# A change to a kernel

A Trainium2 kernel in raw Bass. Each change is traced through the code before it is run; then its result is given, and at the end why.

## The inputs

From the reference program:

~~~python
kernel_name = 'mk_xattn_ffn_d1_seqx_r4_3e3110'
~~~

The reference program's inputs, by name, type and shape:

~~~text
x: float32 [1, 2048, 256]
ctx_1024: float32 [1, 1601, 256]
L0_xattn_Wq: float32 [256, 256]
L0_xattn_bq: float32 [256]
L0_xattn_Wk: float32 [256, 256]
L0_xattn_bk: float32 [256]
L0_xattn_Wv: float32 [256, 256]
L0_xattn_bv: float32 [256]
L0_xattn_Wo: float32 [256, 256]
L0_xattn_bo: float32 [256]
L0_ffn_W_in: float32 [256, 1024]
L0_ffn_b_in: float32 [1024]
L0_ffn_W_out: float32 [1024, 256]
L0_ffn_b_out: float32 [256]
~~~

## The kernel

This version passes the check below. Parts that the changes do not touch are left out, as marked.

~~~python
import concourse.bass as bass
from concourse import mybir
from contextlib import ExitStack
import numpy as np
T = 2048
TC = 1601
D = 256
FF = 1024
NA, NB = 128, 16
NS, NG, NJ = 64, 16, 4
NM = 32
TOPK = int(2 * np.log(T))
AF = TC // NB
def shape_tables():
    a, b = np.arange(NA), np.arange(NB)
    F = np.zeros((NA, NS, 2))
    for s in range(NS):
        F[:, s, 0] = np.cos(2 * np.pi * ((s * a) % NA) / NA)
        F[:, s, 1] = -np.sin(2 * np.pi * ((s * a) % NA) / NA)
    F[:, 0, 1] = 1.0 - 2.0 * (a % 2)
    U = np.zeros((NS, NM, NB, 2))
    V = np.zeros((NS, NM, NB, 2))
# ... lines 23 to 43 left out
    P = V * (sign / D)[:, :, None, None]
    UR, UI, W = np.zeros_like(U), np.zeros_like(U), np.zeros_like(V)
# ... lines 46 to 49 left out
    rows = [AF + 1 if x < TC - AF * NB else AF for x in range(NB)]
    ind = np.stack([F[0:rows[x]].sum(0) for x in range(NB)], 1)
    def by_row(x):
        return x.reshape(NG, NJ, NM, 32).transpose(1, 2, 0, 3).reshape(128, -1)
    out = {
# ... lines 55 to 62 left out
        "G": np.concatenate([np.tile(np.eye(NG), (NJ, 1)), np.zeros((64, NG))], 0),
# ... lines 64 to 75 left out
def build(nc, x, ctx_in, wqT, wkT, wvT, wo, winT, wout, cols, rows, tab, out, at):
    f32, bf16, f16 = mybir.dt.float32, mybir.dt.bfloat16, mybir.dt.float16
    ALU, ACT, AX = mybir.AluOpType, mybir.ActivationFunctionType, mybir.AxisListType
    MAGIC = 12582912.0
    TAKEN = -3.3e38
    NCONST = tab.shape[1]
    es = ExitStack()
    with es:
        SL = 4096
        arena = es.enter_context(nc.sbuf_tensor("arena", [128, 9 * SL], f32))
        def slot(n, cols=SL, skip=0):
            return arena[:, n * SL + skip:n * SL + skip + cols]
        xs = slot(0)
        cx = slot(1)
        xh = slot(2)
        xt = slot(3)
        BU = slot(4, 2048).rearrange("p (g c) -> p g c", g=NG)
        NM_ = slot(4, 2048, 2048).rearrange("p (g c) -> p g c", g=NG)
        BUT = slot(3, 2048).rearrange("p (g c) -> p g c", g=NG)
        MIX = slot(3, 2048, 2048).rearrange("p (g c) -> p g c", g=NG)
# ... lines 96 to 99 left out
        H = arena[:, 1 * SL:5 * SL].rearrange("p (f t) -> p f t", f=8)
# ... lines 101 to 105 left out
        def sb(name, shape, dt=f32):
            return es.enter_context(nc.sbuf_tensor(name, shape, dt))
        tabs = sb("tabs", [128, NCONST])
        def tb(name, p=128):
            return tabs[0:p, at[name][0]:at[name][1]]
        def tb3(name):
            return tb(name).rearrange("p (g c) -> p g c", g=NG)
        wqT_s, wkT_s, wvT_s, wo_s = (slot(6, 512, 512 * i).rearrange("p (h n) -> p h n", h=2) for i in range(4))
# ... lines 114 to 117 left out
        bvb = slot(6, 256, 2304).rearrange("p (h n) -> p h n", h=2)
        winq = sb("winq", [128, 2, FF], bf16)
        woutq = sb("woutq", [128, 8, D], f16)
        colv = sb("colv", [128, 14])
        rowv = sb("rowv", [128, 2 * D])
        scr = sb("scr", [128, 4, 1024])
        scr16 = scr[:].rearrange("p n c -> p (n c)").bitcast(mybir.dt.int16)\
                      .rearrange("p (n c two) -> p n c two", n=4, two=2)[:, :, :, 0]
# ... lines 126 to 129 left out
        pr2 = scr[:, 1, 0:512].rearrange("p (g c) -> p g c", g=NG)
        own = scr[0:NS, 1, 512:1024]
        ownq = scr[0:NS, 3, 256:768]
        ins = sb("ins", [NS, NM])
        sm = sb("sm", [128, 704])
        sq = [0]
        def small(n, p=128):
            sq[0] += n
            return sm[0:p, sq[0] - n:sq[0]]
# ... lines 139 to 144 left out
        ab, mean, ex, wn, eq, pre, gone = (small(16) for _ in range(7))
# ... lines 146 to 161 left out
        ps = es.enter_context(nc.psum_tensor("ps", [128, 8, 512], f32))
        def sem(name):
            return es.enter_context(nc.semaphore(name))
        names = ("ld_F ld_wqk ld_tab ld_wv ld_win ld_wout ld_col ld_row "
                 "pe dve_link act_link pool_const bu_ready xb_ready bt_zero x2b_ready nz_ready "
                 "xh_a xh_d qt_ready wqk_ready qc_ready bkb_ready qb_ready ownq_ready qbs_ready wvo_ready bvo_ready bvb_ready gram_a gram_d ab_ready own_ready "
                 "mean_ready cand_ready v16_ready ex_ready eq_ready wn_ready "
                 "w1_ready vh_ready mix_ready bt_ready w2_ready nm_ready os_a os_d tr_a x2_ready sd_ready "
                 "var_ready rs_ready y_a y_d yt_ready am_ready a1_ready ysc_ready winq_ready "
                 "wom_ready wg_ready rf_ready yu_ready yhi_ready yq_ready h_ready hm_ready ha_ready hsc_ready "
                 "yq_scale hhi_first hu_a hu_d hu_p nm_a nm_c hhi_ready hq_ready o_ready out_done ct_ready ones_ready rs2_ready pool_chain xt_a xt_d identb_ready").split()
        S = {n: sem(n) for n in names}
# ... lines 174 to 176 left out
        order = []
        order += [("HT", 0)] + [("CD", i) for i in range(8)] + [("GG", 0), ("SM", 0)]
        order += [("XD", i) for i in range(4)] + [("WVO", 0)] + [("XD", i) for i in range(4, 8)] + [("BVO", 0)] + [("QP", i) for i in range(8)]
        order += [("QB1", 0), ("GR", 0), ("GR", 1), ("QB2", 0), ("GR", 2), ("GR", 3), ("UU", 0), ("WB", 0), ("WB", 1)]
        order += [("VP", 0), ("IN", 0), ("VP", 1), ("ME", 0), ("TM", 0), ("VP", 2), ("BC", 0)]
        order += [("VP", 3), ("EQ", 0), ("VP", 4), ("W1", 0), ("W2", 0), ("VP", 5), ("VP", 6)]
        order += [("MX", 0), ("MX", 1), ("VP", 7)] + [("OO", i) for i in range(4)] + [("MX", 2), ("MX", 3)]
        order += [("OO", i) for i in range(4, 8)] + [("TR", 0), ("TR", 1)]
# ... lines 185 to 194 left out
        emptied = {
# ... lines 196 to 205 left out
            "BVO": lambda i: [(S["bvo_ready"], 1)],
            "UU": lambda i: [(S["ab_ready"], 1)],
            "VP": lambda i: [(S["vh_ready"], i + 1)],
            "IN": lambda i: [(S["own_ready"], 1)],
            "ME": lambda i: [(S["mean_ready"], 1)],
            "MX": lambda i: [(S["mix_ready"], i + 1)],
            "WG1": lambda i: [(S["wg_ready"], 1)],
            "WG2": lambda i: [(S["rf_ready"], 1)],
            "WB": lambda i: [(S["winq_ready"], i + 1)],
            "TM": lambda i: [(S["cand_ready"], 1)],
            "BC": lambda i: [(S["v16_ready"], 1)],
            "EQ": lambda i: [(S["wn_ready"], 1)],
            "W1": lambda i: [(S["w1_ready"], 1)],
# ... lines 219 to 230 left out
        ACT_SHARE = (2, 3, 3, 2)
        DVE_ROUNDS = (0, 1, 3, 7, 11)
        POOL_ROUNDS = (5, 9, 13)
        def piece(h, n):
            return h[:, n % 8, 1024 * (n // 8):1024 * (n // 8) + 1024]
        def rounded_by(n):
            by_dve, by_pool = sum(k <= n for k in DVE_ROUNDS), sum(k <= n for k in POOL_ROUNDS)
            if n in DVE_ROUNDS:
                return S["hu_d"], by_dve
            return (S["hu_p"], by_pool) if n in POOL_ROUNDS else (S["hu_a"], n + 1 - by_dve - by_pool)
        def bank(stage, i):
            return ps[:, nth[stage, i] % 8, :]
        def filled(eng, stage, i):
            eng.wait_ge(S["pe"], nth[stage, i] + 1)
        def take_bank(pe, stage, i):
            n = nth[stage, i]
            if n >= 8:
                prev, k = order[n - 8]
                for s, v in emptied[prev](k):
                    pe.wait_ge(s, v)
            return bank(stage, i)
        block = es.enter_context(nc.Block())
        @block.sync
        def _(sp):
            c3 = ctx_in[0, 0:AF * NB, :].rearrange("(a b) d -> a b d", b=NB)
            cs = cx.rearrange("p (b d) -> p b d", b=NB)
            sp.dma_start(tb("F"), tab[:, at["F"][0]:at["F"][1]]).then_inc(S["ld_F"], 16)
            sp.dma_start(cs[0:AF, 0:2, :], c3[:, 0:2, :]).then_inc(ld_ctx[0], 16)
            sp.dma_start(cs[AF:AF + 1, 0, :], ctx_in[0, AF * NB:TC, :]).then_inc(ld_ctx[4], 16)
            sp.dma_start(cs[0:AF, 2:4, :], c3[:, 2:4, :]).then_inc(ld_rest, 16)
            for i in range(1, 4):
                sp.dma_start(cs[0:AF, 4 * i:4 * i + 4, :], c3[:, 4 * i:4 * i + 4, :]).then_inc(ld_ctx[i], 16)
            sp.dma_start(colv[:], cols).then_inc(S["ld_col"], 16)
            x3 = x[0].rearrange("(a b) d -> a (b d)", b=NB)
            for i in range(4):
                sp.dma_start(xs[:, 1024 * i:1024 * i + 1024], x3[:, 1024 * i:1024 * i + 1024]).then_inc(ld_xs[i], 16)
                if i == 1:
                    for w_s, w in ((wqT_s, wqT), (wkT_s, wkT)):
                        sp.dma_start(w_s, w.rearrange("(h p) n -> p h n", p=128)).then_inc(S["ld_wqk"], 16)
            sp.dma_start(wvT_s, wvT.rearrange("(h p) n -> p h n", p=128)).then_inc(S["ld_wv"], 16)
            sp.dma_start(wo_s, wo.rearrange("(h p) n -> p h n", p=128)).then_inc(S["ld_wv"], 16)
            sp.dma_start(tabs[:, at["UT"][0]:NCONST], tab[:, at["UT"][0]:NCONST]).then_inc(S["ld_tab"], 16)
            sp.dma_start(rowv[:], rows[0:1, :].to_broadcast([128, 2 * D])).then_inc(S["ld_row"], 16)
            sp.dma_start(wraw[:, 0:2048].rearrange("p (f d) -> p f d", f=8),
                         winT.rearrange("(f p) d -> p f d", p=128)).then_inc(S["ld_win"], 16)
            sp.dma_start(wraw[:, 2048:4096].rearrange("p (f d) -> p f d", f=8),
                         wout.rearrange("(f p) d -> p f d", p=128)).then_inc(S["ld_wout"], 16)
            o3 = out[0].rearrange("(a b) d -> a (b d)", b=NB)
            for i in range(8):
                sp.wait_ge(S["o_ready"], i + 1)
                sp.dma_start(o3[:, 512 * i:512 * i + 512], xs[:, 512 * i:512 * i + 512]).then_inc(S["out_done"], 16)
            sp.wait_ge(S["out_done"], 8 * 16)
        def reciprocal_root(e, lo, hi, chain, first):
            r, n_, w = rs[:, lo:hi], nt[:, lo:hi], mv[:, lo:hi, 1]
            chain(first)
            chain(e.scalar_tensor_tensor(out=n_, in0=w, scalar=1e-5, in1=r, op0=ALU.add, op1=ALU.mult))
            chain(e.scalar_tensor_tensor(out=n_, in0=n_, scalar=-0.5, in1=r, op0=ALU.mult, op1=ALU.mult))
            chain(e.scalar_tensor_tensor(out=r, in0=n_, scalar=1.5, in1=r, op0=ALU.add, op1=ALU.mult))
            return e.scalar_tensor_tensor(out=nmr[:, lo:hi], in0=mv[:, lo:hi, 0], scalar=-1.0, in1=r,
                                          op0=ALU.mult, op1=ALU.mult)
        @block.gpsimd
        def _(pool):
            g = nc.gpsimd
            chained = [0]
            def chain(ins_):
                chained[0] += 1
                ins_.then_inc(S["pool_chain"], 1)
                pool.wait_ge(S["pool_chain"], chained[0])
            g.memset(ones[:], 1.0).then_inc(S["ones_ready"], 1)
            pool.wait_ge(S["ones_ready"], 1)
            g.memset(one, 1.0)
            g.memset(inv[:], 1.0 / 32767.0)
            g.memset(posM, MAGIC)
            g.memset(eps, 1e-5)
            g.memset(mhalf, -0.5)
            g.memset(BU, 0.0).then_inc(S["pool_const"], 1)
            g.memset(NM_, 0.0).then_inc(S["nz_ready"], 1)
            pool.wait_ge(S["nz_ready"], 1)
            pool.wait_ge(S["ld_tab"], 16)
            g.tensor_copy(identb[:], tb("I")).then_inc(S["identb_ready"], 1)
            pool.wait_ge(S["identb_ready"], 1)
            filled(pool, "QP", 7)
            g.memset(BUT, 0.0).then_inc(S["bt_zero"], 1)
            pool.wait_ge(S["bt_zero"], 1)
            pool.wait_ge(S["ld_row"], 16)
            pool.wait_ge(S["xh_a"], 2)
            pool.wait_ge(S["xh_d"], 2)
            x3 = xs.rearrange("p (b d) -> p b d", b=NB)
            g.tensor_tensor(x3, x3, rowv[:, 0:D].unsqueeze(1).to_broadcast([128, NB, D]), ALU.add).then_inc(S["xb_ready"], 1)
            pool.wait_ge(S["xb_ready"], 1)
            pool.wait_ge(S["var_ready"], 5)
            q = slice(8, 12)
            chain(g.tensor_scalar(ve, mv[:, q, 1], 1e-5, None, ALU.add))
# ... lines 324 to 328 left out
            chain(g.tensor_tensor(nmr[:, q], mv[:, q, 0], rs[:, q], ALU.mult))
            g.tensor_scalar(nmr[:, q], nmr[:, q], -1.0, None, ALU.mult).then_inc(S["rs2_ready"], 1)
            pool.wait_ge(S["rs2_ready"], 1)
            pool.wait_ge(S["yq_ready"], 4)
            g.tensor_tensor(x3, x3, rowv[:, D:2 * D].unsqueeze(1).to_broadcast([128, NB, D]), ALU.add).then_inc(S["x2b_ready"], 1)
            pool.wait_ge(S["hsc_ready"], 1)
            for n in POOL_ROUNDS:
                pool.wait_ge(S["hq_ready"], n - 3)
                g.tensor_scalar(scr[:, n % 4, :], piece(H, n), hsc, MAGIC, ALU.mult, ALU.add).then_inc(S["hu_p"], 1)
        def spectrum(h, q):
            return cx[:, h * 2048:(h + 1) * 2048].rearrange("p (b s r) -> p b s r", b=NB, r=2)[:, :, 16 * q:16 * q + 16]
        def spread(buf, h, bq):
            v = buf[:, h * 2048:(h + 1) * 2048].rearrange("p (s b r) -> p b s r", b=NB, r=2)
            return v[:, 4 * bq:4 * bq + 4]
        @block.scalar
        def _(act):
            a = nc.scalar
            linked = [0]
            def link(ins_):
                linked[0] += 1
                ins_.then_inc(S["act_link"], 1)
                act.wait_ge(S["act_link"], linked[0])
            act.wait_ge(S["pool_const"], 1)
            a.activation(warm[:, 0:1], one, ACT.Sqrt)
            for i in range(8):
                filled(act, "CD", i)
                a.copy(spread(ct, i % 2, i // 2), bank("CD", i).rearrange("p (b s r) -> p b s r", b=4, r=2)).then_inc(S["ct_ready"], 1)
            x3 = xs.rearrange("p (b d) -> p b d", b=NB)
            xh3 = xh.rearrange("p (b d) -> p b d", b=NB)
            y3 = yn.rearrange("p (b d) -> p b d", b=NB)
            def normalise_x(k):
                act.wait_ge(S["var_ready"], k + 1)
                a.activation(sd[:, 8 * k:8 * k + 8], mv[:, 8 * k:8 * k + 8, 1], ACT.Sqrt, bias=eps).then_inc(S["sd_ready"], 1)
                act.wait_ge(S["rs_ready"], k + 1)
                for b in range(8 * k + 4, 8 * k + 8):
                    ins_ = a.activation(xh3[:, b, :], x3[:, b, :], ACT.Identity, bias=nmr[:, b:b + 1], scale=rs[:, b:b + 1])
                ins_.then_inc(S["xh_a"], 1)
            normalise_x(0)
            filled(act, "GG", 0)
            a.copy(wqk[:].rearrange("p h n -> p (h n)"), bank("GG", 0)).then_inc(S["wqk_ready"], 1)
            filled(act, "SM", 0)
            link(a.copy(wqbk[:], bank("SM", 0)[:, 0:D]))
            link(a.copy(bqbk, bank("SM", 0)[:, D + 2:D + 3]))
            a.mul(bqk, bank("SM", 0)[:, D:D + 2], float(NA)).then_inc(S["qc_ready"], 1)
            normalise_x(1)
            for i in range(0, 8, 2):
                if i == 4:
                    filled(act, "WVO", 0)
                    a.copy(wvo[:].rearrange("p h n -> p (h n)"), bank("WVO", 0)).then_inc(S["wvo_ready"], 1)
                filled(act, "XD", i)
                a.copy(spread(xt, 0, i // 2), bank("XD", i).rearrange("p (b s r) -> p b s r", b=4, r=2)).then_inc(S["xt_a"], 1)
            filled(act, "BVO", 0)
            a.copy(bvo[:], bank("BVO", 0)[:, 0:D]).then_inc(S["bvo_ready"], 1)
            act.wait_ge(S["ld_tab"], 16)
            for j in range(NJ):
                q = slice(32 * j, 32 * j + 32)
                a.copy(BU[q, :, q], tb3("UT")[q]).then_inc(S["bu_ready"], 1)
            act.wait_ge(S["qc_ready"], 1)
            for i in range(8):
                h, c = i // 4, i % 4
# ... lines 389 to 391 left out
                if c == 0:
                    a.activation(dst[:, 0:32:2], src[:, 0:32:2], ACT.Identity, bias=bqk[:, h:h + 1])
                    a.copy(dst[:, 1:32:2], src[:, 1:32:2])
                    a.copy(dst[:, 32:512], src[:, 32:512]).then_inc(S["qt_ready"], 1)
                else:
                    a.copy(dst, src).then_inc(S["qt_ready"], 1)
            for i in range(4):
                filled(act, "GR", i)
                for j in (0, 1):
                    q = slice(32 * j, 32 * j + 32)
                    ins_ = a.copy(gram[q, 4 * i:4 * i + 4, :],
                                  bank("GR", i).rearrange("p (g c) -> p g c", g=4)[q, :, q])
                ins_.then_inc(S["gram_a"], 1)
            for i in range(2):
                filled(act, "WB", i)
                a.copy(winq[:, i, :], bank("WB", i).bitcast(bf16)).then_inc(S["winq_ready"], 1)
            act.wait_ge(S["bt_zero"], 1)
            for j in range(NJ):
                q = slice(32 * j, 32 * j + 32)
                a.copy(BUT[q, :, q], tb3("U")[q]).then_inc(S["bt_ready"], 1)
            a.activation(warm[:, 0:1], one, ACT.Exp)
            act.wait_ge(S["v16_ready"], 1)
            link(a.mul(negmx, v16[:, 0:1], -1.0))
            a.activation(exv[:, 0:TOPK], v16[:, 0:TOPK], ACT.Exp, bias=negmx, accum_out=zr)
            a.activation(ex, mean, ACT.Exp, bias=negmx).then_inc(S["ex_ready"], 1)
            def mixed(*units):
                for i in units:
                    filled(act, "MX", i)
                    a.copy(MIX[:, 4 * i:4 * i + 4, :].rearrange("p g c -> p (g c)"), bank("MX", i)).then_inc(S["mix_ready"], 1)
            def place(h):
                act.wait_ge(S["nm_c"], h + 1)
                gs = slice(8 * h, 8 * h + 8)
                for j in (0, 1):
                    q = slice(32 * j, 32 * j + 32)
                    ins_ = a.copy(NM_[q, gs, q], pr1[q, gs])
                ins_.then_inc(S["nm_a"], 1)
# ... lines 428 to 430 left out
            for i in range(0, 8, 2):
                if i == 4:
                    mixed(2, 3)
                filled(act, "OO", i)
                a.copy(spectrum(0, i // 2), bank("OO", i).rearrange("p (s b r) -> p b s r", b=NB, r=2)).then_inc(S["os_a"], 1)
            a.activation(warm[:, 0:1], one, ACT.Sqrt)
            def transposed(k):
                for i in (2 * k, 2 * k + 1):
                    filled(act, "TY", i)
                    a.copy(qt.rearrange("p (h t) -> p h t", h=2)[:, :, 256 * i:256 * i + 256],
                           bank("TY", i).rearrange("p (h t) -> p h t", h=2)).then_inc(S["yt_ready"], 1)
            def normalise(k):
                act.wait_ge(*(S["rs2_ready"], 1) if k == 2 else (S["rs_ready"], 4 if k == 3 else 3))
                for b in range(4 * k, 4 * k + ACT_SHARE[k]):
                    ins_ = a.activation(y3[:, b, :], x3[:, b, :], ACT.Identity, bias=nmr[:, b:b + 1], scale=rs[:, b:b + 1])
                ins_.then_inc(S["y_a"], 1)
            def turned(i):
                filled(act, "TR", i)
                a.copy(ct[:, 512 * i:512 * i + 512], bank("TR", i)).then_inc(S["tr_a"], 1)
            def deviation(lo, hi):
                act.wait_ge(S["var_ready"], hi + 2)
                a.activation(sd[:, 4 * lo:4 * hi], mv[:, 4 * lo:4 * hi, 1], ACT.Sqrt, bias=eps).then_inc(S["sd_ready"], 1)
            for i in range(8):
                turned(i)
# ... lines 455 to 480 left out
            def rounded(n):
                if n >= 4:
                    act.wait_ge(S["hq_ready"], n - 3)
                a.activation(scr[:, n % 4, :], piece(H, n),
                             ACT.Identity, bias=posM, scale=hsc).then_inc(S["hu_a"], 1)
            def high(n):
                if n == 0:
                    a.mul(piece(Hhi, 0)[:, 0:512], piece(H, 0)[:, 0:512], hrf[:, 0:1]).then_inc(S["hhi_first"], 1)
                    a.mul(piece(Hhi, 0)[:, 512:1024], piece(H, 0)[:, 512:1024], hrf[:, 0:1]).then_inc(S["hhi_ready"], 1)
                    return
                a.mul(piece(Hhi, n), piece(H, n), hrf[:, n % 8:n % 8 + 1]).then_inc(S["hhi_ready"], 1)
# ... lines 492 to 496 left out
        def _(dve):
            v = nc.vector
            linked = [0]
            def link(ins_):
                linked[0] += 1
                ins_.then_inc(S["dve_link"], 1)
                dve.wait_ge(S["dve_link"], linked[0])
            x3 = xs.rearrange("p (b d) -> p b d", b=NB)
            xh3 = xh.rearrange("p (b d) -> p b d", b=NB)
            def vproj(i):
                filled(dve, "VP", i)
                for k in range(2):
                    gg = 2 * i + k
                    ins_ = v.scalar_tensor_tensor(out=xh[:, 256 * gg:256 * gg + 256], in0=bvo[:],
                                                  scalar=tb("IND")[:, gg:gg + 1],
                                                  in1=bank("VP", i)[:, 256 * k:256 * k + 256],
                                                  op0=ALU.mult, op1=ALU.add)
                ins_.then_inc(S["vh_ready"], 1)
            def spread_bins(dst, src):
                return v.tensor_tensor(dst.rearrange("s (g b r) -> s g b r", g=NG, r=2),
                                       src[0:NS, 0:NM].rearrange("s (r b) -> s b r", r=2).unsqueeze(1).to_broadcast([NS, NG, NB, 2]),
                                       tb("G", NS).unsqueeze(2).unsqueeze(3).to_broadcast([NS, NG, NB, 2]), ALU.mult)
            def normalise_x(k):
                dve.wait_ge(S["sd_ready"], k + 1)
                reciprocal_root(v, 8 * k, 8 * k + 8, link, v.reciprocal(rs[:, 8 * k:8 * k + 8], sd[:, 8 * k:8 * k + 8])).then_inc(S["rs_ready"], 1)
                for b in range(8 * k, 8 * k + 4):
                    ins_ = v.tensor_scalar(xh3[:, b, :], x3[:, b, :], mv[:, b, 0:1], rs[:, b:b + 1], ALU.subtract, ALU.mult)
                ins_.then_inc(S["xh_d"], 1)
            dve.wait_ge(S["ld_col"], 16)
            v.tensor_copy(bkb, colv[:, 0:2].unsqueeze(2).to_broadcast([128, 2, 128])).then_inc(S["bkb_ready"], 1)
            v.tensor_copy(bvb, colv[:, 4:6].unsqueeze(2).to_broadcast([128, 2, 128])).then_inc(S["bvb_ready"], 1)
            def statistics_x(*chunks):
                for i in chunks:
                    dve.wait_ge(ld_xs[i], 16)
                    for b in range(4 * i, 4 * i + 4):
                        ins_ = v.bn_stats(st[:, b, :], x3[:, b, :])
                    if i % 2:
                        link(ins_)
                        for b in range(4 * i - 4, 4 * i + 4):
                            ins_ = v.bn_aggr(mv[:, b, :], st[:, b, :])
                        ins_.then_inc(S["var_ready"], 1)
# ... lines 538 to 552 left out
            link(ins_)
            v.tensor_scalar(qb, qb, bqbk, None, ALU.add).then_inc(S["qb_ready"], 1)
            dve.wait_ge(S["ld_win"], 16)
            win3 = wraw[:, 0:2048].rearrange("p (f d) -> p f d", f=8)
# ... lines 557 to 566 left out
            link(v.tensor_scalar(wom, wom, 1e-8, None, ALU.max))
            v.tensor_reduce(wg, wom, AX.X, ALU.max).then_inc(S["wom_ready"], 1)
            link(v.reciprocal(ss2, wom))
            link(v.tensor_scalar(ss2, ss2, 127.0, None, ALU.mult))
            def quantise_out(f):
                link(v.tensor_scalar(wtmp, wou3[:, f, :], ss2[:, f:f + 1], MAGIC, ALU.mult, ALU.add))
                link(v.tensor_scalar(woutq[:, f, :], wtmp, MAGIC, None, ALU.subtract))
            dve.wait_ge(S["ld_tab"], 16)
            filled(dve, "QB1", 0)
            spread_bins(ownq, bank("QB1", 0)).then_inc(S["ownq_ready"], 1)
            for i in range(4):
                if i == 2:
                    filled(dve, "QB2", 0)
                    link(v.tensor_tensor(pr1, bank("QB2", 0).rearrange("p (g c) -> p g c", g=NG), tb3("U"), ALU.mult))
                    link(v.tensor_reduce(qbs, pr1, AX.X, ALU.add))
                    v.tensor_tensor(qbs, qbs, tb("INDF"), ALU.mult).then_inc(S["qbs_ready"], 1)
                filled(dve, "GR", i)
                for j in (2, 3):
                    q = slice(32 * j, 32 * j + 32)
                    ins_ = v.tensor_copy(gram[q, 4 * i:4 * i + 4, :],
                                         bank("GR", i).rearrange("p (g c) -> p g c", g=4)[q, :, q])
                ins_.then_inc(S["gram_d"], 1)
                for f in range(2 * i, 2 * i + 2):
                    quantise_out(f)
            filled(dve, "UU", 0)
            link(v.tensor_tensor(pr1, bank("UU", 0).rearrange("p (g c) -> p g c", g=NG), tb3("U"), ALU.mult))
            link(v.tensor_reduce(ab, pr1, AX.X, ALU.add))
            dve.wait_ge(S["qbs_ready"], 1)
            link(v.tensor_tensor(ab, ab, qbs, ALU.add))
            v.tensor_tensor(pr2, tb3("P"), ab.unsqueeze(2).to_broadcast([128, NG, 32]), ALU.mult)\
             .then_inc(S["ab_ready"], 1)
            dve.wait_ge(S["bvo_ready"], 1)
            vproj(0)
            filled(dve, "IN", 0)
            link(v.tensor_tensor(own.rearrange("s (g c) -> s g c", g=NG), bank("IN", 0)[0:NS, :].rearrange("s (g c) -> s g c", g=NG),
                                 tb("G", NS).unsqueeze(2).to_broadcast([NS, NG, NM]), ALU.mult))
            v.tensor_reduce(ins[:], own.rearrange("s (g c) -> s c g", g=NG), AX.X, ALU.add).then_inc(S["own_ready"], 1)
            vproj(1)
            filled(dve, "ME", 0)
            v.tensor_copy(mean, bank("ME", 0)[:, 0:NB]).then_inc(S["mean_ready"], 1)
            filled(dve, "TM", 0)
            tm = bank("TM", 0)[0:NB, 0:128]
            link(v.max(m16[:, 0:8], tm))
            link(v.match_replace(left, m16[:, 0:8], tm, TAKEN))
            link(v.max(m16[:, 8:16], left))
            v.tensor_tensor(cand.rearrange("p (k i) -> p k i", k=NB), m16.unsqueeze(1).to_broadcast([NB, NB, NB]),
                            tb("DK", NB).rearrange("p (k i) -> p k i", k=NB), ALU.mult).then_inc(S["cand_ready"], 1)
            vproj(2)
            filled(dve, "BC", 0)
            bc = bank("BC", 0)[:, 0:256]
            link(v.max(v16[:, 0:8], bc))
            link(v.match_replace(left2, v16[:, 0:8], bc, TAKEN))
            v.max(v16[:, 8:16], left2).then_inc(S["v16_ready"], 1)
            dve.wait_ge(S["v16_ready"], 1)
            last_v = v16[:, TOPK - 1:TOPK]
            link(v.tensor_scalar(eq, mean, last_v, None, ALU.is_equal))
            v.reduce_sum(eqrow, eq, AX.X).then_inc(S["eq_ready"], 1)
            link(v.tensor_scalar(eqv[:, 0:TOPK], v16[:, 0:TOPK], last_v, None, ALU.is_equal))
            link(v.reduce_sum(neq, eqv[:, 0:TOPK], AX.X))
# ... lines 626 to 633 left out
            filled(dve, "W1", 0)
            spread_bins(own, bank("W1", 0)).then_inc(S["w1_ready"], 1)
            vproj(3)
            filled(dve, "W2", 0)
            w2 = bank("W2", 0).rearrange("p (g c) -> p g c", g=NG)
            for h in range(2):
                gs = slice(8 * h, 8 * h + 8)
                v.tensor_tensor(pr1[:, gs], w2[:, gs], tb3("UR")[:, gs], ALU.mult)
                v.tensor_tensor(pr2[:, gs], w2[:, gs], tb3("UI")[:, gs], ALU.mult).then_inc(S["w2_ready"], 1)
                dve.wait_ge(S["w2_ready"], h + 1)
                v.tensor_reduce(r1[:, gs], pr1[:, gs], AX.X, ALU.add)
                link(v.tensor_reduce(r2[:, gs], pr2[:, gs], AX.X, ALU.add))
                v.tensor_tensor(pr1[:, gs], tb3("V")[:, gs], r1[:, gs].unsqueeze(2).to_broadcast([128, 8, 32]), ALU.mult)
                link(v.tensor_tensor(pr2[:, gs], tb3("W")[:, gs], r2[:, gs].unsqueeze(2).to_broadcast([128, 8, 32]), ALU.mult))
                v.tensor_tensor(pr1[:, gs], pr1[:, gs], pr2[:, gs], ALU.add).then_inc(S["nm_c"], 1)
                dve.wait_ge(S["nm_c"], h + 1)
                for j in (2, 3):
# ... lines 651 to 658 left out
                    vproj(7)
            for i in range(1, 8, 2):
                filled(dve, "OO", i)
                v.tensor_copy(spectrum(1, i // 2), bank("OO", i).rearrange("p (s b r) -> p b s r", b=NB, r=2)).then_inc(S["os_d"], 1)
            dve.wait_ge(S["xb_ready"], 1)
            y3 = yn.rearrange("p (b d) -> p b d", b=NB)
            def statistics(k):
                for i in (2 * k, 2 * k + 1):
                    filled(dve, "IV", i)
                    v.tensor_tensor(xs[:, 512 * i:512 * i + 512], bank("IV", i), xs[:, 512 * i:512 * i + 512], ALU.add)\
                     .then_inc(S["x2_ready"], 1)
                    dve.wait_ge(S["x2_ready"], i + 1)
                    for b in (2 * i, 2 * i + 1):
                        ins_ = v.bn_stats(st[:, b, :], x3[:, b, :])
                link(ins_)
                for b in range(4 * k, 4 * k + 4):
                    ins_ = v.bn_aggr(mv[:, b, :], st[:, b, :])
                ins_.then_inc(S["var_ready"], 1)
            def roots(lo, hi, n):
                dve.wait_ge(S["sd_ready"], n)
                reciprocal_root(v, 4 * lo, 4 * hi, link, v.reciprocal(rs[:, 4 * lo:4 * hi], sd[:, 4 * lo:4 * hi]))\
                    .then_inc(S["rs_ready"], 1)
                dve.wait_ge(S["rs_ready"], n)
            def normalise(k):
                for b in range(4 * k + ACT_SHARE[k], 4 * k + 4):
                    ins_ = v.tensor_scalar(y3[:, b, :], x3[:, b, :], mv[:, b, 0:1], rs[:, b:b + 1], ALU.subtract, ALU.mult)
                ins_.then_inc(S["y_d"], 1)
            def largest(k):
                dve.wait_ge(S["y_a"], k + 1)
                dve.wait_ge(S["y_d"], k + 1)
                return v.tensor_reduce(ym[:, k:k + 1], y3[:, 4 * k:4 * k + 4, :].rearrange("p b d -> p (b d)"), AX.X,
                                       ALU.max, apply_absolute_value=True)
# ... lines 691 to 714 left out
            def y_round(c):
                v.tensor_scalar(scr[:, c, :].rearrange("p (h t) -> p h t", h=2), yt3[:, :, 512 * c:512 * c + 512],
                                ysc, MAGIC, ALU.mult, ALU.add).then_inc(S["yu_ready"], 1)
            def y_low(c):
                dve.wait_ge(S["yu_ready"], c + 1)
                v.tensor_tensor(ylo[:, :, 512 * c:512 * c + 512], scr16[:, c, :].rearrange("p (h t) -> p h t", h=2),
                                yhi[:, :, 512 * c:512 * c + 512], ALU.subtract).then_inc(S["yq_ready"], 1)
# ... lines 722 to 752 left out
            def rounded(n):
                if n >= 4:
                    dve.wait_ge(S["hq_ready"], n - 3)
                v.tensor_scalar(scr[:, n % 4, :], piece(H, n), hsc, MAGIC, ALU.mult, ALU.add).then_inc(S["hu_d"], 1)
            def low(n):
                f = n % 8
                dve.wait_ge(S["hhi_ready"], n + 1)
                dve.wait_ge(*rounded_by(n))
                part = (Hlo5 if f < 4 else Hlo8)[:, f % 4, 1024 * (n // 8):1024 * (n // 8) + 1024]
                v.scalar_tensor_tensor(out=part, in0=scr16[:, n % 4, :], scalar=rf[:, f:f + 1], in1=piece(Hhi, n),
                                       op0=ALU.mult, op1=ALU.subtract).then_inc(S["hq_ready"], 1)
            def final(i):
                filled(dve, "M2", i)
                v.scalar_tensor_tensor(out=xs[:, 512 * i:512 * i + 512], in0=bank("M2", i), scalar=sc2,
                                       in1=xs[:, 512 * i:512 * i + 512], op0=ALU.mult, op1=ALU.add)\
                 .then_inc(S["o_ready"], 1)
# ... lines 769 to 781 left out
        def _(pe):
            t = nc.tensor
            F = tb("F")
            def done(ins_):
                ins_.then_inc(S["pe"], 1)
            def keep_clock(i, n):
                o = take_bank(pe, "HT", i)
                for _ in range(n):
                    last = t.matmul(o[:, 0:256], ones[:].bitcast(bf16)[:, 0:128], ones[:].bitcast(bf16), start=True, stop=True)
                done(last)
# ... lines 792 to 827 left out
            def vproj(i):
                o = take_bank(pe, "VP", i)
                for m in range(2):
                    for k in range(2):
                        c0 = 2048 * k + 128 * (2 * i + m)
                        last = t.matmul(o[:, 256 * m:256 * m + 256], ct[:, c0:c0 + 128], wvo[:, k, :],
                                        start=(k == 0), stop=(k == 1))
                done(last)
# ... lines 836 to 874 left out
            def gramian(i):
                pe.wait_ge(S["qt_ready"], 5 + i)
                o = take_bank(pe, "GR", i)
                for m in range(4):
                    g = 4 * i + m
                    for k in range(2):
                        c0 = 2048 * k + 128 * g
                        last = t.matmul(o[:, 128 * m:128 * m + 128], ct[:, c0:c0 + 128], qt[:, c0:c0 + 128],
                                        start=(k == 0), stop=(k == 1))
                done(last)
            def second_step(i):
                pe.wait_ge(S["gram_a"], i + 1)
                pe.wait_ge(S["gram_d"], i + 1)
                for g in range(4 * i, 4 * i + 4):
                    last = t.matmul(bank("UU", 0)[:, 32 * g:32 * g + 32], BU[:, g, :], gram[:, g, :], start=True, stop=True)
                return last
            pe.wait_ge(S["ct_ready"], 8)
            gramian(0)
            gramian(1)
            pe.wait_ge(S["ownq_ready"], 1)
            o = take_bank(pe, "QB2", 0)
            done(t.matmul(o, tb("JT", NS), ownq, start=True, stop=True))
            pe.wait_ge(S["bu_ready"], NJ)
            take_bank(pe, "UU", 0)
            second_step(0)
# ... lines 900 to 905 left out
            for h in range(2):
# ... lines 907 to 909 left out
                done(last)
            pe.wait_ge(S["wvo_ready"], 1)
            vproj(0)
            pe.wait_ge(S["ab_ready"], 1)
            o = take_bank(pe, "IN", 0)
            done(t.matmul(o[0:NS, :], tb("J"), pr2.rearrange("p g c -> p (g c)"), start=True, stop=True))
            vproj(1)
            pe.wait_ge(S["own_ready"], 1)
            o = take_bank(pe, "ME", 0)
            for r in range(2):
                last = t.matmul(o[:, 0:NB], tb("FR", NS)[:, 128 * r:128 * r + 128], ins[:, r:NM:2],
                                start=(r == 0), stop=(r == 1))
            done(last)
            pe.wait_ge(S["mean_ready"], 1)
            o = take_bank(pe, "TM", 0)
            done(t.transpose(o[0:NB, 0:128], mean, tb("I")))
            vproj(2)
            pe.wait_ge(S["cand_ready"], 1)
            o = take_bank(pe, "BC", 0)
            done(t.matmul(o[:, 0:256], ones[0:NB, :], cand, start=True, stop=True))
            vproj(3)
            pe.wait_ge(S["eq_ready"], 1)
            o = take_bank(pe, "EQ", 0)
            done(t.matmul(o[:, 0:1], tb("L"), eqrow, start=True, stop=True))
# ... lines 934 to 944 left out
            def mix(*units):
                for i in units:
                    pe.wait_ge(S["nm_ready"], i // 2 + 1)
                    pe.wait_ge(S["nm_a"], i // 2 + 1)
                    o = take_bank(pe, "MX", i)
                    for m in range(4):
                        g = 4 * i + m
                        last = t.matmul(o[:, 128 * m:128 * m + 128], BUT[:, g, :], NM_[:, g, :], start=True, stop=True)
                    done(last)
            def attend(*units):
                for i in units:
                    q, h = i // 2, i % 2
                    pe.wait_ge(S["vh_ready"], 2 * q + 2)
                    pe.wait_ge(S["mix_ready"], q + 1)
                    o = take_bank(pe, "OO", i)
                    for m in range(4):
                        g = 4 * q + m
                        last = t.matmul(o[:, 128 * m:128 * m + 128], xh[:, 256 * g + 128 * h:256 * g + 128 * h + 128], MIX[:, g, :],
                                        start=True, stop=True)
                    done(last)
            def turn(i):
                o = take_bank(pe, "TR", i)
                for m in range(2):
                    for h in range(2):
                        c0 = 2048 * h + 128 * (2 * i + m)
                        last = t.transpose(o[:, 256 * m + 128 * h:256 * m + 128 * h + 128], cx[:, c0:c0 + 128], tb("I"))
                done(last)
            def inverse(i):
                pe.wait_ge(S["tr_a"], i + 1)
                done(t.matmul(take_bank(pe, "IV", i), tb("FT"), ct[:, 512 * i:512 * i + 512], start=True, stop=True))
# ... lines 975 to 1042 left out
            def product(o, k, part, c, f, start=False, stop=False):
                t0 = 128 * (8 * c + k)
                return t.matmul(o[k // 2][:, 256 * (k % 2):256 * (k % 2) + 256], part[:, t0:t0 + 128], woutq[:, f, :],
                                start=start, stop=stop)
            for c in range(2):
                o = [take_bank(pe, "M2", 4 * c + k) for k in range(4)]
                def high_products(f):
                    if c == 0 and f == 0:
                        pe.wait_ge(S["hhi_first"], 1)
                    else:
                        pe.wait_ge(S["hhi_ready"], 8 * c + f + 1)
                    for k in range(8):
                        if c == 0 and f == 0 and k == 4:
                            pe.wait_ge(S["hhi_ready"], 1)
                        product(o, k, Hhi[:, f], c, f, start=(f == 0 and k % 2 == 0))
                def low_products(f):
                    pe.wait_ge(S["hq_ready"], 8 * c + f + 1)
                    for k in range(8):
                        product(o, k, (Hlo5 if f < 4 else Hlo8)[:, f % 4], c, f)
# ... lines 1062 to 1073 left out
def kernel(x, ctx_1024, L0_xattn_Wq, L0_xattn_bq, L0_xattn_Wk, L0_xattn_bk, L0_xattn_Wv, L0_xattn_bv,
           L0_xattn_Wo, L0_xattn_bo, L0_ffn_W_in, L0_ffn_b_in, L0_ffn_W_out, L0_ffn_b_out):
    import concourse.bacc as bacc
    from concourse.bass_utils import run_bass_kernel_spmd
    def cols(v):
        return np.asarray(v).reshape(-1, 128).T
    tab, at = shape_tables()
    arrays = {
        "x": x, "ctx_in": ctx_1024, "wqT": np.asarray(L0_xattn_Wq).T, "wkT": np.asarray(L0_xattn_Wk).T,
        "wvT": np.asarray(L0_xattn_Wv).T,
        "wo": L0_xattn_Wo, "winT": np.asarray(L0_ffn_W_in).T, "wout": L0_ffn_W_out,
        "cols": np.concatenate([cols(L0_xattn_bk), cols(L0_xattn_bq), cols(L0_xattn_bv), cols(L0_ffn_b_in)], 1),
        "rows": np.concatenate([np.asarray(L0_xattn_bo), np.asarray(L0_ffn_b_out)])[None],
        "tab": tab,
    }
    arrays = {k: np.ascontiguousarray(v) for k, v in arrays.items()}
    nc = bacc.Bacc("TRN2", target_bir_lowering=False, num_devices=1)
    aps = {k: nc.dram_tensor(k + "_dram", v.shape, mybir.dt.from_np(v.dtype), kind="ExternalInput").ap()
           for k, v in arrays.items()}
    out = nc.dram_tensor("out_dram", (1, T, D), mybir.dt.float32, kind="ExternalOutput").ap()
# ... lines 1094 to 1097 left out
~~~

## The check

Each version is built for the chip and then run in the instruction-level simulator with its race detector on. The run must end, and the outputs must be finite and agree with the reference within bounds. A version can fail by a data race, a semaphore race, a deadlock, NaN or inf, wrong values, a read of memory that it has not written, or a refusal by the build. The simulator fills memory that was never written with NaN and refuses most reads of bytes that still belong to an earlier tile.

## Change 1, to the kernel above

~~~diff
--- before.py
+++ after.py
@@ -118,8 +118,8 @@
         bvb = slot(6, 256, 2304).rearrange("p (h n) -> p h n", h=2)
         winq = sb("winq", [128, 2, FF], bf16)
         woutq = sb("woutq", [128, 8, D], f16)
-        colv = sb("colv", [128, 14])
-        rowv = sb("rowv", [128, 2 * D])
+        colv = sb("colv", [128, 16])
+        rowv = sb("rowv", [128, D])
         scr = sb("scr", [128, 4, 1024])
         scr16 = scr[:].rearrange("p n c -> p (n c)").bitcast(mybir.dt.int16)\
                       .rearrange("p (n c two) -> p n c two", n=4, two=2)[:, :, :, 0]
@@ -131,6 +131,8 @@
         own = scr[0:NS, 1, 512:1024]
         ownq = scr[0:NS, 3, 256:768]
         ins = sb("ins", [NS, NM])
+        tms = sb("tms", [NB, 128])
+        abx = sb("abx", [128, NG * 65])
         sm = sb("sm", [128, 704])
         sq = [0]
         def small(n, p=128):
@@ -163,8 +165,8 @@
         def sem(name):
             return es.enter_context(nc.semaphore(name))
         names = ("ld_F ld_wqk ld_tab ld_wv ld_win ld_wout ld_col ld_row "
-                 "pe dve_link act_link pool_const bu_ready xb_ready bt_zero x2b_ready nz_ready "
-                 "xh_a xh_d qt_ready wqk_ready qc_ready bkb_ready qb_ready ownq_ready qbs_ready wvo_ready bvo_ready bvb_ready gram_a gram_d ab_ready own_ready "
+                 "pe dve_link act_link pool_const bu_ready z_a z_d bt_zero x2b_ready nz_ready "
+                 "xh_a xh_d qt_ready wqk_ready qc_ready bkb_ready qb_ready ownq_ready qbs_ready wvo_ready bvo_ready bvb_ready gram_a gram_d abx_zero tm_ready ab_ready ins_ready "
                  "mean_ready cand_ready v16_ready ex_ready eq_ready wn_ready "
                  "w1_ready vh_ready mix_ready bt_ready w2_ready nm_ready os_a os_d tr_a x2_ready sd_ready "
                  "var_ready rs_ready y_a y_d yt_ready am_ready a1_ready ysc_ready winq_ready "
@@ -178,7 +180,7 @@
         order += [("HT", 0)] + [("CD", i) for i in range(8)] + [("GG", 0), ("SM", 0)]
         order += [("XD", i) for i in range(4)] + [("WVO", 0)] + [("XD", i) for i in range(4, 8)] + [("BVO", 0)] + [("QP", i) for i in range(8)]
         order += [("QB1", 0), ("GR", 0), ("GR", 1), ("QB2", 0), ("GR", 2), ("GR", 3), ("UU", 0), ("WB", 0), ("WB", 1)]
-        order += [("VP", 0), ("IN", 0), ("VP", 1), ("ME", 0), ("TM", 0), ("VP", 2), ("BC", 0)]
+        order += [("VP", 0), ("IN", 0), ("VP", 1), ("TM", 0), ("ME", 0), ("VP", 2), ("BC", 0)]
         order += [("VP", 3), ("EQ", 0), ("VP", 4), ("W1", 0), ("W2", 0), ("VP", 5), ("VP", 6)]
         order += [("MX", 0), ("MX", 1), ("VP", 7)] + [("OO", i) for i in range(4)] + [("MX", 2), ("MX", 3)]
         order += [("OO", i) for i in range(4, 8)] + [("TR", 0), ("TR", 1)]
@@ -206,13 +208,13 @@
             "BVO": lambda i: [(S["bvo_ready"], 1)],
             "UU": lambda i: [(S["ab_ready"], 1)],
             "VP": lambda i: [(S["vh_ready"], i + 1)],
-            "IN": lambda i: [(S["own_ready"], 1)],
+            "IN": lambda i: [(S["ins_ready"], 1)],
             "ME": lambda i: [(S["mean_ready"], 1)],
             "MX": lambda i: [(S["mix_ready"], i + 1)],
             "WG1": lambda i: [(S["wg_ready"], 1)],
             "WG2": lambda i: [(S["rf_ready"], 1)],
             "WB": lambda i: [(S["winq_ready"], i + 1)],
-            "TM": lambda i: [(S["cand_ready"], 1)],
+            "TM": lambda i: [(S["cand_ready"], 1), (S["tm_ready"], 1)],
             "BC": lambda i: [(S["v16_ready"], 1)],
             "EQ": lambda i: [(S["wn_ready"], 1)],
             "W1": lambda i: [(S["w1_ready"], 1)],
@@ -270,7 +272,7 @@
             sp.dma_start(wvT_s, wvT.rearrange("(h p) n -> p h n", p=128)).then_inc(S["ld_wv"], 16)
             sp.dma_start(wo_s, wo.rearrange("(h p) n -> p h n", p=128)).then_inc(S["ld_wv"], 16)
             sp.dma_start(tabs[:, at["UT"][0]:NCONST], tab[:, at["UT"][0]:NCONST]).then_inc(S["ld_tab"], 16)
-            sp.dma_start(rowv[:], rows[0:1, :].to_broadcast([128, 2 * D])).then_inc(S["ld_row"], 16)
+            sp.dma_start(rowv[:], rows[0:1, :].to_broadcast([128, D])).then_inc(S["ld_row"], 16)
             sp.dma_start(wraw[:, 0:2048].rearrange("p (f d) -> p f d", f=8),
                          winT.rearrange("(f p) d -> p f d", p=128)).then_inc(S["ld_win"], 16)
             sp.dma_start(wraw[:, 2048:4096].rearrange("p (f d) -> p f d", f=8),
@@ -309,15 +311,11 @@
             pool.wait_ge(S["ld_tab"], 16)
             g.tensor_copy(identb[:], tb("I")).then_inc(S["identb_ready"], 1)
             pool.wait_ge(S["identb_ready"], 1)
+            g.memset(abx[:], 0.0).then_inc(S["abx_zero"], 1)
             filled(pool, "QP", 7)
             g.memset(BUT, 0.0).then_inc(S["bt_zero"], 1)
             pool.wait_ge(S["bt_zero"], 1)
-            pool.wait_ge(S["ld_row"], 16)
-            pool.wait_ge(S["xh_a"], 2)
-            pool.wait_ge(S["xh_d"], 2)
             x3 = xs.rearrange("p (b d) -> p b d", b=NB)
-            g.tensor_tensor(x3, x3, rowv[:, 0:D].unsqueeze(1).to_broadcast([128, NB, D]), ALU.add).then_inc(S["xb_ready"], 1)
-            pool.wait_ge(S["xb_ready"], 1)
             pool.wait_ge(S["var_ready"], 5)
             q = slice(8, 12)
             chain(g.tensor_scalar(ve, mv[:, q, 1], 1e-5, None, ALU.add))
@@ -329,14 +327,17 @@
             chain(g.tensor_tensor(nmr[:, q], mv[:, q, 0], rs[:, q], ALU.mult))
             g.tensor_scalar(nmr[:, q], nmr[:, q], -1.0, None, ALU.mult).then_inc(S["rs2_ready"], 1)
             pool.wait_ge(S["rs2_ready"], 1)
+            pool.wait_ge(S["ld_row"], 16)
             pool.wait_ge(S["yq_ready"], 4)
-            g.tensor_tensor(x3, x3, rowv[:, D:2 * D].unsqueeze(1).to_broadcast([128, NB, D]), ALU.add).then_inc(S["x2b_ready"], 1)
+            g.tensor_tensor(x3, x3, rowv[:].unsqueeze(1).to_broadcast([128, NB, D]), ALU.add).then_inc(S["x2b_ready"], 1)
             pool.wait_ge(S["hsc_ready"], 1)
             for n in POOL_ROUNDS:
                 pool.wait_ge(S["hq_ready"], n - 3)
                 g.tensor_scalar(scr[:, n % 4, :], piece(H, n), hsc, MAGIC, ALU.mult, ALU.add).then_inc(S["hu_p"], 1)
         def spectrum(h, q):
             return cx[:, h * 2048:(h + 1) * 2048].rearrange("p (b s r) -> p b s r", b=NB, r=2)[:, :, 16 * q:16 * q + 16]
+        def constant_bin(h):
+            return cx[:, h * 2048:(h + 1) * 2048:128]
         def spread(buf, h, bq):
             v = buf[:, h * 2048:(h + 1) * 2048].rearrange("p (s b r) -> p b s r", b=NB, r=2)
             return v[:, 4 * bq:4 * bq + 4]
@@ -410,6 +411,9 @@
                 q = slice(32 * j, 32 * j + 32)
                 a.copy(BUT[q, :, q], tb3("U")[q]).then_inc(S["bt_ready"], 1)
             a.activation(warm[:, 0:1], one, ACT.Exp)
+            filled(act, "TM", 0)
+            a.copy(tms[:], bank("TM", 0)[0:NB, 0:128]).then_inc(S["tm_ready"], 1)
+            act.wait_ge(S["mean_ready"], 1)
             act.wait_ge(S["v16_ready"], 1)
             link(a.mul(negmx, v16[:, 0:1], -1.0))
             a.activation(exv[:, 0:TOPK], v16[:, 0:TOPK], ACT.Exp, bias=negmx, accum_out=zr)
@@ -432,7 +436,12 @@
                 if i == 4:
                     mixed(2, 3)
                 filled(act, "OO", i)
-                a.copy(spectrum(0, i // 2), bank("OO", i).rearrange("p (s b r) -> p b s r", b=NB, r=2)).then_inc(S["os_a"], 1)
+                ins_ = a.copy(spectrum(0, i // 2), bank("OO", i).rearrange("p (s b r) -> p b s r", b=NB, r=2))
+                if i == 0:
+                    ins_.then_inc(S["z_a"], 1)
+                    act.wait_ge(S["z_a"], 1)
+                    ins_ = a.activation(constant_bin(0), constant_bin(0), ACT.Identity, bias=colv[:, 14:15])
+                ins_.then_inc(S["os_a"], 1)
             a.activation(warm[:, 0:1], one, ACT.Sqrt)
             def transposed(k):
                 for i in (2 * k, 2 * k + 1):
@@ -593,17 +602,14 @@
             link(v.tensor_reduce(ab, pr1, AX.X, ALU.add))
             dve.wait_ge(S["qbs_ready"], 1)
             link(v.tensor_tensor(ab, ab, qbs, ALU.add))
-            v.tensor_tensor(pr2, tb3("P"), ab.unsqueeze(2).to_broadcast([128, NG, 32]), ALU.mult)\
-             .then_inc(S["ab_ready"], 1)
+            dve.wait_ge(S["abx_zero"], 1)
+            v.tensor_tensor(abx.rearrange("p (g c) -> p g c", g=NG)[:, :, 0:NS:NG], ab.unsqueeze(2).to_broadcast([128, NG, NJ]),
+                            tb("J")[:, 0:NS:NG].unsqueeze(1).to_broadcast([128, NG, NJ]), ALU.mult).then_inc(S["ab_ready"], 1)
             dve.wait_ge(S["bvo_ready"], 1)
             vproj(0)
             filled(dve, "IN", 0)
-            link(v.tensor_tensor(own.rearrange("s (g c) -> s g c", g=NG), bank("IN", 0)[0:NS, :].rearrange("s (g c) -> s g c", g=NG),
-                                 tb("G", NS).unsqueeze(2).to_broadcast([NS, NG, NM]), ALU.mult))
-            v.tensor_reduce(ins[:], own.rearrange("s (g c) -> s c g", g=NG), AX.X, ALU.add).then_inc(S["own_ready"], 1)
+            v.tensor_copy(ins[:], bank("IN", 0)[0:NS, 0:NM]).then_inc(S["ins_ready"], 1)
             vproj(1)
-            filled(dve, "ME", 0)
-            v.tensor_copy(mean, bank("ME", 0)[:, 0:NB]).then_inc(S["mean_ready"], 1)
             filled(dve, "TM", 0)
             tm = bank("TM", 0)[0:NB, 0:128]
             link(v.max(m16[:, 0:8], tm))
@@ -611,6 +617,8 @@
             link(v.max(m16[:, 8:16], left))
             v.tensor_tensor(cand.rearrange("p (k i) -> p k i", k=NB), m16.unsqueeze(1).to_broadcast([NB, NB, NB]),
                             tb("DK", NB).rearrange("p (k i) -> p k i", k=NB), ALU.mult).then_inc(S["cand_ready"], 1)
+            filled(dve, "ME", 0)
+            v.tensor_copy(mean, bank("ME", 0)[:, 0:NB]).then_inc(S["mean_ready"], 1)
             vproj(2)
             filled(dve, "BC", 0)
             bc = bank("BC", 0)[:, 0:256]
@@ -659,8 +667,12 @@
                     vproj(7)
             for i in range(1, 8, 2):
                 filled(dve, "OO", i)
-                v.tensor_copy(spectrum(1, i // 2), bank("OO", i).rearrange("p (s b r) -> p b s r", b=NB, r=2)).then_inc(S["os_d"], 1)
-            dve.wait_ge(S["xb_ready"], 1)
+                ins_ = v.tensor_copy(spectrum(1, i // 2), bank("OO", i).rearrange("p (s b r) -> p b s r", b=NB, r=2))
+                if i == 1:
+                    ins_.then_inc(S["z_d"], 1)
+                    dve.wait_ge(S["z_d"], 1)
+                    ins_ = v.tensor_scalar(constant_bin(1), constant_bin(1), colv[:, 15:16], None, ALU.add)
+                ins_.then_inc(S["os_d"], 1)
             y3 = yn.rearrange("p (b d) -> p b d", b=NB)
             def statistics(k):
                 for i in (2 * k, 2 * k + 1):
@@ -912,17 +924,19 @@
             vproj(0)
             pe.wait_ge(S["ab_ready"], 1)
             o = take_bank(pe, "IN", 0)
-            done(t.matmul(o[0:NS, :], tb("J"), pr2.rearrange("p g c -> p (g c)"), start=True, stop=True))
+            for g in range(NG):
+                last = t.matmul(o[0:NS, 0:NM], abx[:, NS * g:NS * g + NS], tb3("P")[:, g, :], start=(g == 0), stop=(g == NG - 1))
+            done(last)
             vproj(1)
-            pe.wait_ge(S["own_ready"], 1)
-            o = take_bank(pe, "ME", 0)
+            pe.wait_ge(S["ins_ready"], 1)
+            o = take_bank(pe, "TM", 0)
             for r in range(2):
-                last = t.matmul(o[:, 0:NB], tb("FR", NS)[:, 128 * r:128 * r + 128], ins[:, r:NM:2],
+                last = t.matmul(o[0:NB, 0:128], ins[:, r:NM:2], tb("FR", NS)[:, 128 * r:128 * r + 128],
                                 start=(r == 0), stop=(r == 1))
             done(last)
-            pe.wait_ge(S["mean_ready"], 1)
-            o = take_bank(pe, "TM", 0)
-            done(t.transpose(o[0:NB, 0:128], mean, tb("I")))
+            pe.wait_ge(S["tm_ready"], 1)
+            o = take_bank(pe, "ME", 0)
+            done(t.transpose(o[:, 0:NB], tms[:], tb("I", NB)[:, 0:NB]))
             vproj(2)
             pe.wait_ge(S["cand_ready"], 1)
             o = take_bank(pe, "BC", 0)
@@ -1082,8 +1096,8 @@
         "x": x, "ctx_in": ctx_1024, "wqT": np.asarray(L0_xattn_Wq).T, "wkT": np.asarray(L0_xattn_Wk).T,
         "wvT": np.asarray(L0_xattn_Wv).T,
         "wo": L0_xattn_Wo, "winT": np.asarray(L0_ffn_W_in).T, "wout": L0_ffn_W_out,
-        "cols": np.concatenate([cols(L0_xattn_bk), cols(L0_xattn_bq), cols(L0_xattn_bv), cols(L0_ffn_b_in)], 1),
-        "rows": np.concatenate([np.asarray(L0_xattn_bo), np.asarray(L0_ffn_b_out)])[None],
+        "cols": np.concatenate([cols(L0_xattn_bk), cols(L0_xattn_bq), cols(L0_xattn_bv), cols(L0_ffn_b_in), cols(L0_xattn_bo)], 1),
+        "rows": np.asarray(L0_ffn_b_out)[None],
         "tab": tab,
     }
     arrays = {k: np.ascontiguousarray(v) for k, v in arrays.items()}
~~~

### Trace

1. The diff, hunk by hunk:
 - colv 14→16 columns, rowv 2D→D, new tms [16,128] and abx [128,1040].
 - Semaphores: xb_ready and own_ready go; z_a, z_d, abx_zero, tm_ready and ins_ready come.
 - order: TM now precedes ME.
 - emptied: IN waits ins_ready, TM waits cand_ready and tm_ready.
 - The row DMA is D wide.
 - Pool zeroes abx and loses the first x3 add with its waits. ld_row moves before the second add. constant_bin is added.
 - ACT copies bank TM to tms, waits mean_ready, and adds colv[:,14] in the OO loop.
 - DVE fills abx instead of pr2, copies ins, moves the mean copy after cand, and adds colv[:,15].
 - PE: IN becomes 16 matmuls, TM is computed directly, ME is a transpose of tms.
 - Host: cols gains bo, rows keeps only b_out.

2. Shapes of the loads. cols is 2+2+2+8+2 = 16 columns and colv is 16 wide. rows is (1,256) against rowv [128,256]. These agree. Growth is 4160+512+8−1024 = 3656 bytes per partition. NCONST and several buffers are left out, so no total can be formed.

3. abx indexing. The write uses `"p (g c) -> p g c", g=NG` over 1040, so c = 65, with columns 0,16,32,48. The address is 65g+16j = 64g+(16j+g). PE reads `abx[:, NS * g:NS * g + NS]`. For g=0 the nonzero columns are 0,16,32,48; for g=7 they are 7,23,39,55; for g=15 they are 15,31,47,63. The last read ends at 1024, inside 1040. `"G"` tiles eye(NG) NJ times, so row 16j+g belongs to group g, as the old mask had it. The value is ab[p,g]·J[p,16j]; it matches the old J[p,16j+g] if J depends only on j. J is in left-out lines. Operands are [128,64] and [128,32], output [64,32], start at g=0 and stop at g=15: one legal accumulation group.

4. Who zeroes abx before DVE writes? Pool's memset increments abx_zero, and `dve.wait_ge(S["abx_zero"], 1)` stands before the write. PE reads after ab_ready. The memset waits only on ld_tab and identb, so it cannot block. `abx.rearrange` is called on the tensor handle; the tensor form of rearrange exists in the language, so nothing printed refuses it.

5. The mean path. TM: `ins[:, r:NM:2]` [64,16] against FR [64,128] gives [16,128], the transpose of the old mean. ME: transpose of tms [16,128] with a [16,16] identity gives [128,16]. The equality test against v16 needs mean to carry the same bits as tm; mean comes from bank TM by copy and transpose.

6. Banks. Eight before TM are GR2, GR3, UU, WB0, WB1, VP0, IN, VP1, so TM reuses GR2's bank and ME reuses GR3's. After TM come ME, VP2, BC, VP3, EQ, VP4, W1, W2; W2 takes TM's bank and waits both cand_ready and tm_ready. VP5 takes ME's and waits mean_ready. PE issues TM, ME, VP2 in the same order as the list.

7. Could it deadlock? PE stops for tm_ready; ACT gives it after GR, WB and the BUT copies. bt_zero comes from Pool after QP 7. DVE stops at filled ME after cand, and nothing before ME on PE needs the mean. ACT's mean_ready wait comes after tm_ready is given. No cycle.

8. Is mean safe for its readers? ACT waits mean_ready. On DVE the old detour through PE's mean_ready wait is gone. The mean copy is followed by vproj(2), links, and `dve.wait_ge(S["v16_ready"], 1)` on a later DVE instruction. The queue is strict FIFO and the passing r1/r2 pair leans on a later link in the same way.

9. Removed block: xb_ready, xh_a 2 and xh_d 2. DVE's first write to xs now follows filled IV, whose PE side waits tr_a. ACT increments tr_a after its normalise_x reads. Pool's writes of nmr[8:12] wait var_ready 5, which is the third statistics call and is also behind tr_a. ld_row is waited for before the remaining add. Closed.

10. Constant bin. The layout is (b s r), 128 per b, so a step of 128 names s=0, r=0 for all 16 b. These lie in the q=0 copy; z_a and z_d order copy before update, and os_a and os_d still count four each. colv has landed for ACT through DVE's ld_col wait and rs_ready. The query path scales its bias by NA for an unnormalised forward transform; here bo goes in unscaled. Whether FT's constant row is 1 or 1/128 is in left-out lines, so this stays open and is not counted.

11. Who reads bank TM, and when? ACT: `filled(act, "TM", 0)` then `a.copy(tms[:], bank("TM", 0)[0:NB, 0:128])`. DVE: `filled(dve, "TM", 0)` then `link(v.max(m16[:, 0:8], tm))` and match_replace on the same tm. Both wait for the same PE count only. Neither waits for tm_ready or cand_ready before its read. Both touch partitions 0–15 of one bank, quadrant 0. The Trainium skill's PSUM page says two engines on one bank and quadrant at once raise PSUM_COLLISION, ScalarE read against VectorE read included, and return wrong data.

12. Is there an indirect order? ME needs tm_ready and DVE waits for ME only after cand, so ACT's copy is before DVE's mean copy but not before v.max. ACT can be idle at the TM wait once its BUT copies are done, and DVE likewise after vproj(1), so both start on one semaphore edge. By contrast the printed GR reads split ACT to quadrants 0,1 and DVE to 2,3, and OO splits by bank. This pair has no such separation.

13. Weighing. The arithmetic, bank rotation, waits and liveness hold on printed lines. The one unclosed fault is the unordered ACT and DVE access of bank TM in quadrant 0. It is a read pair, so it counts only if the check treats bank conflicts between reads as the hardware does. FT's scale is another unseen risk. The forecast is a PSUM bank conflict on TM.

Verdict before the run: it fails with a data race (chance of passing: 45 in 100).

### Result

The version failed with a data race.

~~~text
PsumBankConflict: PSUM bank conflict (core 0): Activation READ(ps) and the earlier DVE READ(ps) both use PSUM bank 1, partitions 0-31, and nothing orders them: the earlier instruction is DVE instruction #152 and engine Activation is only synchronized with DVE instructions through #149.
Prior Instruction I-651 : DVE Max wait:S[pe]>=42 out=[dt.float32@sm_set+354:[[704, 16], [1, 8]]] in=[dt.float32@ps_set+512:[[4096, 16], [1, 128]]]  update:S[dve_link]++1
Current Instruction I-238 : ACT TensorCopy wait:S[pe]>=42 out=[dt.float32@tms_set:[[128, 16], [1, 128]]] in=[dt.float32@ps_set+512:[[4096, 16], [1, 128]]]  update:S[tm_ready]++1
~~~

## Trying a fix

Step 11 found this. I-238 is ACT's copy into `tms`, I-651 is DVE's `v.max`, #152 on DVE; both wait only for `pe` at 42 and read bank 1, partitions 0-31. ACT is synchronized with DVE through #149. DVE must wait for `tm_ready` before reading.

~~~diff
--- before.py
+++ after.py
@@ -612,4 +612,5 @@
             vproj(1)
             filled(dve, "TM", 0)
+            dve.wait_ge(S["tm_ready"], 1)
             tm = bank("TM", 0)[0:NB, 0:128]
             link(v.max(m16[:, 0:8], tm))
~~~

ACT's copy now completes before DVE's max and match_replace touch bank TM, so no pair overlaps. ACT needs only PE's TM work and earlier waits to raise `tm_ready`; its `mean_ready` wait comes later, so no cycle appears. Semaphore count and space stay the same. The remaining risks are a fault the conflict hid, such as the order of `mean` on DVE, and the scale of the `bo` constant under the left-out FT table. Passing is likely. Chance of passing: 87 in 100.

The patched version passed the check.

The run confirms that the wait on `tm_ready` removes the conflict and that neither a deadlock nor wrong values follow; the patched version was not run on a chip. It cures the fault. DVE's first max no longer overlaps ACT's copy, and DVE now waits for ACT to get past its `BUT` copies. ACT could instead wait for `cand_ready` before `a.copy(tms[:], bank("TM", 0)[0:NB, 0:128])`.

## Why change 1 failed

Two engines that access one PSUM bank and quadrant need an order between them, even when both only read. The rule comes from the Trainium skill's PSUM page, and the check applies it. `filled` orders each reader behind PE and does not order the readers against each other. Before the change only DVE read bank TM, and ACT had no `tms` copy.

A chip can be harmed. That page states that a ScalarE read and a VectorE read of one bank and quadrant, when they overlap, raise `PSUM_COLLISION`, and that colliding readers mostly get wrong data. Whether the two overlap in a given execution is not run.

The trace in hindsight. Step 11 decided it by quoting the two `filled` waits on TM, and step 12 found no indirect order between them. Recounted: TM has index 41 in `order`, hence bank 1; its reuse of GR2's bank, W2 as the next user, the 3656 bytes of growth and the `abx` columns all hold.

Step 13's doubt, whether a pair of reads counts, is settled by the message. The patched version keeps `constant_bin` with the unscaled bo and the J indexing, so what steps 3 and 10 left to unprinted rows gave no wrong values within the check's bounds. Step 4's list of waits is short: the `abx` memset also stands behind Pool's waits on `ones_ready` and `nz_ready`, which Pool's own earlier memsets raise, so its conclusion holds. Step 8 rested on the links and the `v16_ready` wait on a later DVE instruction, together with queue order and a comparison with the r1/r2 pair. The patched version adds no wait between the mean copy and its reader on DVE, and the check reported nothing there.

To carry over. When a change gives one quadrant of a PSUM bank a second reader on another engine, check that one reader's accesses are ordered, directly or through other waits, after the other's last access and not only after the PE fill, since two reads of one bank and quadrant also conflict.
